# A change to a kernel

A Trainium2 kernel in raw Bass. Each change is traced through the code before it is run; then its result is given, and at the end why.

## The inputs

From the reference program:

~~~python
kernel_name = 'mk_gps_d1_gnn_r8_8b9cd9'
~~~

The reference program's inputs, by name, type and shape:

~~~text
x: float32 [6250, 512]
src: int32 [100000]
dst: int32 [100000]
L0_gnn_W_self: float32 [512, 512]
L0_gnn_W_neigh: float32 [512, 512]
L0_gnn_bias: float32 [512]
L0_gnn_gamma: float32 [512]
L0_gnn_beta: float32 [512]
L0_mix_w_qkv: float32 [1536, 512]
L0_mix_w_out: float32 [512, 512]
L0_mix_b_out: float32 [512]
L0_ffn_gate_w: float32 [8, 512]
L0_ffn_gate_b: float32 [8]
L0_ffn_sw1: float32 [2, 256, 512]
L0_ffn_sb1: float32 [2, 256]
L0_ffn_sw2: float32 [2, 512, 256]
L0_ffn_sb2: float32 [2, 512]
L0_ffn_rw1: float32 [8, 256, 512]
L0_ffn_rb1: float32 [8, 256]
L0_ffn_rw2: float32 [8, 512, 256]
L0_ffn_rb2: float32 [8, 512]
~~~

## The kernel

This version passes the check below. Parts that the changes do not touch are left out, as marked.

~~~python
from contextlib import ExitStack
import concourse.bass as bass
from concourse import mybir
ALU = mybir.AluOpType
ACT = mybir.ActivationFunctionType
AX_X = mybir.AxisListType.X
F32 = mybir.dt.float32
F16 = mybir.dt.float16
I32 = mybir.dt.int32
U32 = mybir.dt.uint32
RMAX = bass.bass_isa.ReduceOp.max
N, D = 6250, 512
E_EDGES = 100000
T = 125
NT = N // T
G = 2
NG = NT // G
GT = G * T
# ... lines 19 to 24 left out
NS = 2
FC = (NS + NE) * FE // 128
CH = 256
# ... lines 28 to 33 stand in the diff
EPS = 1e-5
XS = 2048.0
QS = 16384.0
KVQ, SN, W1, W2, GW, HB, MH = range(7)
PER2 = FC // KC
# ... lines 39 to 45 stand in the diff
    yd = nc.dram_tensor("yd", [MAXS * CH, D], F32).ap()
    with ExitStack() as ctx:
        def sb(name, shape, dt):
            return ctx.enter_context(nc.sbuf_tensor(name, shape, dt))
        names = """
# ... lines 51 to 56 left out
            k_ps k_neg v_ps k_exp k_relu v_sb kf ksum_add ctx_ps
            ksum_ps m_ps ctx_sb ksum_sb kinv_set beta_set mf_set mf_max mh_all mh_scale mh_hi mh_done
            xt_in xg_in q_ps q_neg q_exp q_relu q_phi q_u den_ps q_den q_rec q_hat q_hi q_lo
# ... lines 60 to 68 stand in the diff
            return [sem[name + "0"], sem[name + "1"]]
        Wsn = sb("Wsn", [128, 2, 8, D], F16)
        Wq = sb("Wq", [128, 2, KC, D], F16)
# ... lines 72 to 87 left out
        iota_i = sb("iota_i", [128, T], I32)
        iota_f = sb("iota_f", [128, T], F32)
        iota_e = sb("iota_e", [128, NE], F32)
        ebuf = [sb(f"ebuf{j}", [128, 2 * SLOTS], I32) for j in range(G)]
# ... lines 92 to 95 left out
        after = ohs[0:T, 0:2 * 3 * 2 * NT].bitcast(F32).rearrange("p (r n) -> p r n", r=3)
# ... lines 97 to 103 left out
        sv = sb("sv", [128, 8], F32)
        S_KV, S_Q, S_H, S_W1, S_W2, S_G, S_ATT = range(7)
        ksum = sb("ksum", [128, KC], F32)
        kinv = sb("kinv", [128, KC], F32)
        sched = sb("sched", [1, 2, 64], I32)
# ... lines 109 to 116 left out
        gi = sb("gi", [T, 2, 8], U32)
# ... lines 118 to 123 left out
        before = sb("before", [T, NE], F16)
        place = sb("place", [T, 2, NE], F32)
        placed = sb("placed", [T, 2, 2, NE], F32)
        posf = sb("posf", [T, 2, 2], F32)
        posi = sb("posi", [T, 2, 2], I32)
# ... lines 129 to 137 stand in the diff
        idx = sb("idx", [128, 2], I32)
        sched2 = sb("sched2", [T, 16], I32)
        RING = SLOTS * 2 * D // 2
        region1 = sb("region1", [128, RING], F32)
        ring = region1[:, :].bitcast(F16).rearrange("p (s n) -> p s n", s=SLOTS)
        at = [0]
        def carve(region, n, dt=F32, parts=128):
            words = n if dt == F32 else n // 2
            v = region[0:parts, at[0]:at[0] + words]
            at[0] += words
            assert at[0] <= region.shape[1]
            return v if dt == F32 else v.bitcast(dt)
        xa = [carve(region1, D, parts=T) for _ in range(2)]
        xn = [carve(region1, D, parts=T) for _ in range(2)]
        tab = [carve(region1, 2 * D, F16, T) for _ in range(2)]
        xT = carve(region1, 2 * KC * GT, F16).rearrange("p (s k n) -> p s k n", s=2, k=KC)
        ke = [carve(region1, D, parts=T) for _ in range(2)]
        kr = [carve(region1, D, parts=T) for _ in range(2)]
        kf = [carve(region1, D, parts=T) for _ in range(2)]
        vf = [carve(region1, D, parts=T) for _ in range(2)]
        kacc = carve(region1, D, parts=T)
        at[0] = 0
        tg = carve(region1, 2 * 2 * D, F16).rearrange("p (c n) -> p c n", c=2)
        tTc = carve(region1, 2 * KC * CH, F16).rearrange("p (s k n) -> p s k n", s=2, k=KC)
        gelc = carve(region1, 2 * CH).rearrange("p (c n) -> p c n", c=2)
# ... lines 163 to 168 stand in the diff
        WoutT = carve(region2, KC * D).rearrange("p (k n) -> p k n", k=KC)
        ctxT = carve(region2, KC * 128).rearrange("p (k n) -> p k n", k=KC)
        Mf = carve(region2, KC * D).rearrange("p (k n) -> p k n", k=KC)
        cnt = carve(region2, 64)
        thr = carve(region2, 64)
        row = carve(region2, 8 * 64, parts=1).rearrange("p (r n) -> p r n", r=8)
        tri = carve(region2, 128)
        d_f = carve(region2, EC)
        junk = carve(region2, EC)
        at[0] = 0
        d_i = carve(region2, EC).bitcast(I32)
        n_i = carve(region2, EC).bitcast(I32)
        at[0] = 0
        xg = carve(region2, G * D, parts=T).rearrange("p (j n) -> p j n", j=G)
        xTg = carve(region2, 2 * KC * GT, F16).rearrange("p (s k n) -> p s k n", s=2, k=KC)
        qe = carve(region2, KC * GT).rearrange("p (k n) -> p k n", k=KC)
        hh = carve(region2, G * D)
        qr = hh[:, 0:KC * GT].rearrange("p (k n) -> p k n", k=KC)
        hh = hh[0:T, :].rearrange("p (j n) -> p j n", j=G)
        qh = carve(region2, 2 * KC * GT, F16).rearrange("p (s k n) -> p s k n", s=2, k=KC)
        mean = carve(region2, G * D, parts=T).rearrange("p (j n) -> p j n", j=G)
# ... lines 190 to 204 stand in the diff
            return bank[b][:, 0:2 * GT].rearrange("p (c n) -> p c n", c=2)
        def four(b):
            return bank[b][:, 0:KC * T].rearrange("p (c n) -> p c n", c=KC)
        def parts16(b, n):
            return bank[b][:, :].bitcast(F16).rearrange("p (s k n) -> p s k n", s=2, k=KC)[:, :, :, 0:n]
        def both(j):
            return slice(j * T, (j + 1) * T)
# ... lines 212 to 219 left out
        waiting.append(region1[:, 3 * 2048:3 * 2048 + HID])
        wlist = [(w_kv, region1[:, 0:2 * 2048], Wkv.rearrange("p s k n -> p s (k n)"), KVQ, "kvq_in"),
                 (w_q, region1[:, 2 * 2048:3 * 2048], Wq[:].rearrange("p s k n -> p s (k n)"), KVQ, "kvq_in"),
                 (w_sn, region2[:, 4096:8192], Wsn[:].rearrange("p s k n -> p s (k n)"), SN, "sn_in")]
# ... lines 224 to 229 left out
        def three(ps, xh, xl, wh, wl, first, last):
            wmm(ps, xh, wh, start=first, stop=False)
            wmm(ps, xh, wl, start=False, stop=False)
            return wmm(ps, xl, wh, start=False, stop=last)
        def past(i):
            return not isinstance(i, int) or i > 0
# ... lines 236 to 239 left out
        def _(sp):
# ... lines 241 to 245 left out
            for r, t in enumerate((bias_bc, gamma_bc, beta_bc)):
                sp.dma_start(t[:], rows[r:r + 1, :].partition_broadcast(128)).then_inc(sem["rows_in"], 16)
# ... lines 248 to 253 left out
            sp.dma_start(Mf[0:T, 0, :], rows[3:4, :].partition_broadcast(T)).then_inc(sem["wout_in"], 16)
            def nodes(i):
                for j in range(G):
                    if past(i):
                        sp.wait_ge(sem["ln_out"], 2 * i + j - 1)
                    sp.dma_start(xa[j], x[bass.ds(i * GT + j * T, T), :]).then_inc(pair("x_in")[j], 16)
# ... lines 260 to 262 left out
            def edge_steps(g, j):
# ... lines 264 to 266 left out
                hi = sp.value_load(sched[0:1, 1, bass.ds(t + 1, 1)], min_val=1, max_val=4000)
                with sp.Fori(lo, hi) as r:
                    later = (r - lo + 63) // 64 & 1
                    halves, rows = sp.to_reg(r + 1), sp.to_reg(later * r + 1)
                    sp.wait_ge(sem["agg_half"], halves)
                    sp.wait_ge(sem["ring_in"], rows)
                    off = nc.s_assert_within((first + (r - lo) * SPAN) * 2, 0, 2 * E_EDGES,
                                              skip_runtime_bounds_check_because="a tile has edges / SPAN steps, rounded up")
                    sp.dma_start(ebuf[j][:], edges[bass.ds(off, 2 * SPAN)].rearrange("(p q) -> p q", p=128)).then_inc(sem["e_in"], 16)
            sp.wait_ge(sem["sched_set"], 1)
            edge_steps(0, 0)
            for j in range(G):
                sp.wait_ge(pair("tab_out")[j], 16 * NG)
            sp.wait_ge(sem["xt_out"], 16 * NG)
            sp.wait_ge(sem["m_ps"], KC)
            def load_xt(i):
                if past(i):
                    sp.wait_ge(sem["h_ps"], 2 * i)
                sp.dma_start(xTg.rearrange("p s k n -> p (s k n)"), xnt[bass.ds(i, 1), :, :].rearrange("a p n -> (a p) n")).then_inc(sem["xt_in"], 16)
            def load_x(i):
                if past(i):
                    sp.wait_ge(sem["h_res"], 2 * i)
# ... lines 289 to 295 stand in the diff
                sp.dma_start(table2[bass.ds(i * GT, GT), :].rearrange("(j p) n -> p j n", j=G), tab2).then_inc(sem["rows2_out"], 16)
                sp.wait_ge(sem["tt_sb"], 2 * i + 2)
                sp.dma_start(x2t[bass.ds(i, 1), :, :].rearrange("a p n -> (a p) n"), tT.rearrange("p s k n -> p (s k n)")).then_inc(sem["x2t_out"], 16)
            def group(i, prev, nxt):
# ... lines 300 to 304 left out
                    store_normalised(prev)
                if nxt is not None:
                    load_xt(nxt)
                    load_x(nxt)
                store_x2(i)
            edge_steps(0, 1)
            load_xt(0)
            load_x(0)
            group(0, None, 1)
            with sp.Fori(1, NG - 1) as i:
                group(i, i - 1, i + 1)
            group(NG - 1, NG - 2, None)
            store_normalised(NG - 1)
            sp.wait_ge(sem["agg_end"], NT)
            for e in range(NE):
                sp.dma_start(b2bc[:, e, :], b_2[e:e + 1, :].partition_broadcast(128)).then_inc(sem["b2_in"], 16)
            sp.wait_ge(sem["sched2_set"], 1)
            sp.wait_ge(sem["scat"], 64 * NG)
            for e in range(NE):
# ... lines 324 to 327 left out
                with sp.Fori(lo if e else 1, hi) as r:
# ... lines 329 to 331 left out
                    sp.dma_start(idx[:], slots[bass.ds(off, CH), :].rearrange("(p c) o -> p (c o)", p=128)).then_inc(sem["ix_in"], 16)
            sp.wait_ge(sem["x2_out"], 16 * NG)
            sp.wait_ge(sem["rows2_out"], 16 * NG)
            sp.wait_ge(sem["x2t_out"], 16 * NG)
            for k in range(NS):
                sp.dma_start(sb2[:, k, :], b_2[NE + k:NE + k + 1, :].partition_broadcast(T)).then_inc(sem["sb2_in"], 16)
            def load_turned(i, b, used=True):
# ... lines 339 to 368 stand in the diff
            pool.memset(blk[:], 0.0).then_inc(sem["ident_set"], 1)
            pool.wait_ge(sem["ident_set"], 2)
# ... lines 371 to 381 left out
            pool.iota(tok[:], [[T, 2]], base=-GT, channel_multiplier=1).then_inc(sem["ident_set"], 1)
            pool.wait_ge(sem["disp_set"], 1)
            pool.dma_start(slots.rearrange("(p c) o -> p (c o)", p=128), no_nodes).then_inc(sem["slots_out"], 16)
            pool.wait_ge(sem["mx_all"], 1)
            pool.partition_all_reduce(ma[:, 0:6], mg[:, 0:6], 128, RMAX).then_inc(sem["mx_all"], 1)
            def tabs(i):
# ... lines 388 to 390 left out
                for j in range(G):
                    pool.wait_ge(sem["xn_lo"], 2 * i + j + 1)
                    pool.dma_start(table[bass.ds(i * GT + j * T, T), :], tab[j]).then_inc(pair("tab_out")[j], 16)
# ... lines 394 to 398 left out
            def xt_store(i):
                for j in range(G):
                    pool.wait_ge(sem["xt_lo"], 2 * i + j + 1)
                pool.dma_start(xnt[bass.ds(i, 1), :, :].rearrange("a p n -> (a p) n"), xT.rearrange("p s k n -> p (s k n)")).then_inc(sem["xt_out"], 16)
            pool.wait_ge(sem["w_conv_hi"], NW + 1)
            pool.wait_ge(sem["w_conv_lo"], NW + 1)
            pool.dma_start(yd[MINS * CH:MAXS * CH, :].rearrange("(p r) (h n) -> p (r h) n", p=128, h=2),
                           no_nodes.bitcast(F32)[:, None, 0:D // 2].broadcast_to([128, (MAXS - MINS) * CH // 128 * 2, D // 2])).then_inc(sem["slots_out"], 16)
# ... lines 407 to 414 left out
            for j in range(G):
                pool.wait_ge(pair("tab_out")[j], 16 * NG)
# ... lines 417 to 419 left out
            def gathers(g, j):
# ... lines 421 to 423 left out
                with pool.Fori(lo, hi) as r:
# ... lines 425 to 428 left out
                    for s in range(SPLIT):
                        pool.indirect_dma_start(
                            out=ring[:, s, :], out_offset=None, in_=table,
                            in_offset=bass.IndirectOffsetOnAxis(ap=ebuf[j][:, 2 * s:2 * s + 1].bitcast(U32), axis=0),
# ... lines 433 to 435 left out
                    for s in range(SPLIT, SLOTS):
                        pool.indirect_dma_start(
                            out=ring[:, s, :], out_offset=None, in_=table,
                            in_offset=bass.IndirectOffsetOnAxis(ap=ebuf[j][:, 2 * s:2 * s + 1].bitcast(U32), axis=0),
                        ).then_inc(sem["gathered_b"], 16)
            def dispatch(i):
# ... lines 442 to 444 left out
                for j in range(G):
                    for k in range(2):
# ... lines 447 to 449 left out
                        ).then_inc(sem["scat"], 16)
            def residual(i):
                pool.wait_ge(sem["xg_in"], 16 * (i + 1))
                pool.tensor_tensor(xg, xg, beta_bc[0:T, None, :].broadcast_to([T, G, D]), ALU.add).then_inc(sem["xb"], 1)
# ... lines 454 to 458 left out
            pool.wait_ge(sem["slots_out"], 32)
# ... lines 460 to 475 left out
            pool.wait_ge(sem["agg_end"], NT)
            pool.wait_ge(sem["rows2_out"], 16 * NG)
            def rows_of(r):
# ... lines 479 to 482 left out
                for c in range(2):
                    pool.indirect_dma_start(
                        out=tg[:, c, :], out_offset=None, in_=table2,
                        in_offset=bass.IndirectOffsetOnAxis(ap=idx[:, c:c + 1].bitcast(U32), axis=0),
                    ).then_inc(sem["g_in"], 16)
            pool.wait_ge(sem["sched2_set"], 1)
# ... lines 489 to 491 left out
            with pool.Fori(1, total) as r:
# ... lines 493 to 497 left out
            all_out = pool.to_reg(total * 16 + 16)
            pool.wait_ge(sem["consts"], 1)
# ... lines 500 to 524 stand in the diff
            for n in order:
                _, held, dst, grp, _ = wlist[n]
                if n > FF:
# ... lines 528 to 531 left out
            def hi(i):
                for j in range(G):
                    act.wait_ge(sem["ln_out"], 2 * i + j + 1)
                    if past(i):
                        act.wait_ge(pair("tab_out")[j], 16 * i)
                    act.activation(tab[j][:, 0:D], xn[j], ACT.Copy).then_inc(sem["xn_hi"], 1)
            def features(i):
                for j in range(G):
# ... lines 540 to 542 left out
                    act.activation(kr[j], bank[2 + j][0:T, :], ACT.Relu, scale=sv[0:T, S_KV:S_KV + 1]).then_inc(sem["k_relu"], 1)
# ... lines 544 to 546 left out
                    act.activation(vf[j], bank[4 + j][0:T, :], ACT.Copy, scale=sv[0:T, S_KV:S_KV + 1]).then_inc(sem["v_sb"], 1)
            def hi_t(i):
                for j in range(G):
# ... lines 550 to 554 left out
                    act.activation(xT[:, 0, :, both(j)], four(j), ACT.Copy).then_inc(sem["xt_hi"], 1)
# ... lines 556 to 568 left out
            def split_normalised(i):
                for j in range(G):
                    act.wait_ge(sem["tn_sb"], 2 * i + j + 1)
                    if past(i):
                        act.wait_ge(sem["rows2_out"], 16 * i)
# ... lines 574 to 580 left out
                        act.wait_ge(sem["x2t_out"], 16 * i)
# ... lines 582 to 630 left out
            act.wait_ge(sem["sched2_set"], 1)
# ... lines 632 to 667 left out
                    act.wait_ge(sem["d_f1"], 2 * i + e + 1)
                    if past(i):
                        act.wait_ge(sem["d_lo"], 2 * i + e - 1)
# ... lines 671 to 673 left out
                                       scale=sv[:, S_W1:S_W1 + 1]).then_inc(sem["d_gelu"], 1)
                    act.wait_ge(sem["d_gelu"], 4 * i + 2 * e + 2)
                    if past(i):
                        act.wait_ge(sem["d_f2"], 2 * i)
                    act.activation(hTd[e][:, 0], geld[e], ACT.Copy, scale=sg[:, HB:HB + 1]).then_inc(sem["d_hi"], 1)
            act.wait_ge(sem["x2_out"], 16 * NG)
            act.wait_ge(sem["rows2_out"], 16 * NG)
            act.wait_ge(sem["x2t_out"], 16 * NG)
# ... lines 682 to 685 left out
        def _(pe):
# ... lines 687 to 693 left out
            def turn(i):
                for j in range(G):
# ... lines 696 to 698 left out
                    for k in range(KC):
                        last = pe.transpose(four(j)[:, k, :], xn[j][:, k * 128:(k + 1) * 128], ident[0:T, 0:T])
                    last.then_inc(sem["xt_ps"], 1)
            def keys_values(i):
                for j in range(G):
# ... lines 704 to 707 left out
                    for b, done, used in ((2, "k_ps", "k_relu"), (4, "v_ps", "v_sb")):
# ... lines 709 to 711 left out
                        for k in range(KC):
                            last = three(bank[b + j][0:T, :], xT[:, 0, k, both(j)], xT[:, 1, k, both(j)],
                                         Wkv[:, 0, k, w0:w0 + D], Wkv[:, 1, k, w0:w0 + D], k == 0, k == KC - 1)
                        last.then_inc(sem[done], 1)
            def context(i):
                for j in range(G):
                    pe.wait_ge(sem["kf"], 2 * i + j + 1)
                    pe.wait_ge(sem["v_sb"], 2 * i + j + 1)
                    for p in range(KC):
                        c = slice(128 * p, 128 * p + 128)
                        last = wmm(bank[6][:, c], vf[j][:, c], kf[j][:, c], start=False, stop=False, skip_group_check=True)
# ... lines 723 to 737 left out
            for p in range(KC):
                last = wmm(bank[7][:, p:p + 1], kacc[:, 128 * p:128 * p + 128], ones[0:T, :], start=(p == 0), stop=True, skip_group_check=True)
# ... lines 740 to 744 left out
            def aggregate(g, j):
# ... lines 746 to 752 left out
                with pe.Fori(lo, hi) as r:
# ... lines 754 to 756 left out
                    for s in range(SLOTS):
                        if s == SPLIT:
                            pe.wait_ge(sem["gathered_b"], (r + 1) * (16 * (SLOTS - SPLIT)))
                        for part in range(2):
                            last = wmm(bank[6][0:T, :], oh[:, s, :], ring[:, s, part * D:(part + 1) * D],
# ... lines 762 to 768 left out
            def turn_normalised(i):
                for j in range(G):
# ... lines 771 to 773 left out
                    for part in range(2):
                        for k in range(KC):
                            c = part * D + k * 128
                            last = pe.transpose(parts16(j, T)[:, part, k, :], tab2[:, j, c:c + 128], ident16[0:T, 0:T])
                    last.then_inc(sem["tt_ps"], 1)
            def gate(i):
                pe.wait_ge(sem["tt_sb"], 2 * i + 2)
                for j in range(G):
                    for k in range(KC):
                        last = three(bank[2][0:T, 8 * j:8 + 8 * j], tT[:, 0, k, both(j)], tT[:, 1, k, both(j)],
                                     Wg[:, 0, k, :], Wg[:, 1, k, :], k == 0, k == KC - 1)
                    last.then_inc(sem["gate_ps"], 1)
            def places(i):
                pe.wait_ge(sem["gate_dve"], GATE_STEPS * i + 9)
                for j in range(G):
# ... lines 789 to 792 left out
                    last = wmm(ps, ones16w[0:T, 0:T], before[:], start=False, stop=True)
                last.then_inc(sem["pos_ps"], 1)
            def group(i, prev, nxt):
# ... lines 796 to 798 left out
                for c in range(KC):
                    for k in range(KC):
# ... lines 801 to 804 left out
                        last = wmm(ps, Wq[:, 1, k, f], xTg[:, 0, k, :], start=False, stop=(k == KC - 1))
# ... lines 806 to 809 left out
                for j in range(G):
                    pe.wait_ge(sem["mean_sb"], 2 * i + j + 1)
                    for k in range(KC):
                        last = pe.transpose(four(2 + j)[:, k, :], mean[:, j, k * 128:(k + 1) * 128], ident[0:T, 0:T])
                    last.then_inc(sem["mt_ps"], 1)
                for j in range(G):
# ... lines 816 to 822 left out
                    for k in range(KC):
                        last = three(bank[4 + j][0:T, :], mT[:, 0, k, both(j)], mT[:, 1, k, both(j)],
                                     Wsn[:, 0, KC + k, :], Wsn[:, 1, KC + k, :], False, k == KC - 1)
                    last.then_inc(sem["h_ps"], 1)
                    if j == 0:
# ... lines 828 to 830 left out
                        for c in range(2):
                            pe.wait_ge(sem["q_u"], 4 * i + 2 * c + 2)
                            for k in range(2):
                                last = wmm(two(c)[:, k, :], blk[:], qe[:, 2 * c + k, :], start=True, stop=True)
# ... lines 835 to 843 left out
                for j in range(G):
                    for k in range(KC):
                        last = three(bank[j][0:T, :], qh[:, 0, k, both(j)], qh[:, 1, k, both(j)],
# ... lines 847 to 867 left out
            wmm(bank[2][0:T, 0:NE], ones16w[0:T, 0:T], before[:], start=True, stop=True).then_inc(sem["cnt_ps"], 1)
            pe.wait_ge(sem["sched2_set"], 1)
            def turn_rows(r):
# ... lines 871 to 874 left out
                for c in range(2):
                    for part in range(2):
                        for k in range(KC):
                            f = part * D + k * 128
                            last = pe.transpose(parts16(2 + c, 128)[:, part, k, :], tg[:, c, f:f + 128], ident16[:, :])
                    last.then_inc(sem["ct_ps"], 1)
            def hidden(e, r):
# ... lines 882 to 885 left out
                for c in range(2):
                    f = slice(256 * (NS + e) + 128 * c, 256 * (NS + e) + 128 * c + 128)
                    ps = bank[0][:, c * CH:(c + 1) * CH]
                    for k in range(KC):
                        wmm(ps, w1(0, k, f), tTc[:, 0, k, :], start=(k == 0), stop=False)
                        wmm(ps, w1(0, k, f), tTc[:, 1, k, :], start=False, stop=False)
                        last = wmm(ps, w1(1, k, f), tTc[:, 0, k, :], start=False, stop=(k == KC - 1))
                last.then_inc(sem["ch_ps"], 1)
            def project(e, n):
                pe.wait_ge(sem["c_hi"], n)
                pe.wait_ge(sem["c_lo"], n)
                for j in range(2):
                    pe.wait_ge(sem["y_sb"], 2 * n + j)
                    for c in range(2):
                        f = 2 * (NS + e) + c
                        m = slice(128 * j, 128 * j + 128)
                        last = three(bank[4 + j][:, :], hTc[:, 0, c, m], hTc[:, 1, c, m],
                                     w2(0, f), w2(1, f), c == 0, c == 1)
                    last.then_inc(sem["cp_ps"], 1)
            turn_rows(0)
            for e in range(NE):
# ... lines 907 to 912 left out
                with pe.Fori(lo + 1, hi) as r:
                    hidden(e, r)
                    turn_rows(r + 1)
                    project(e, r)
# ... lines 917 to 923 stand in the diff
                    f = slice(256 * e + 128 * c, 256 * e + 128 * c + 128)
                    ps = two(e)[:, c, :]
                    for k in range(KC):
                        wmm(ps, w1(0, k, f), tTd[b][:, 0, k, :], start=(k == 0), stop=False)
# ... lines 928 to 942 stand in the diff
            last_rows = pe.value_load(sched2[0:1, NE:NE + 1], min_val=2 * NE, max_val=400)
            pe.wait_ge(sem["ct_act"], last_rows + 1)
            pe.wait_ge(sem["ct_dve"], last_rows + 1)
# ... lines 946 to 966 stand in the diff
            dve.tensor_copy(iota_e[:], iota_f[:, 0:NE]).then_inc(sem["iota_set"], 1)
            dve.wait_ge(sem["iota_set"], 2)
            ts(eoff[:], iota_e[:], float(CAP), None, ALU.mult).then_inc(sem["disp_set"], 1)
            dve.wait_ge(sem["ident_set"], 9)
            dve.tensor_copy(ident16[:], ident[:]).then_inc(sem["disp_set"], 1)
            dve.tensor_copy(tri16[:], tri[:]).then_inc(sem["disp_set"], 1)
            ts(thr[:, 0:NT + 1], iota_f[:, 0:NT + 1], float(T), None, ALU.mult).then_inc(sem["iota_set"], 1)
# ... lines 974 to 978 left out
            tt(junk[0:EP, :], d_i[0:EP, :], n_i[0:EP, :], ALU.is_gt).then_inc(sem["edge_viol"], 1)
# ... lines 980 to 982 left out
            for n, (_, held, _, grp, loaded) in enumerate(wlist):
# ... lines 984 to 998 left out
            def scales(c0, c1, sm, n):
                ts(ma[:, c0:c1], ma[:, c0:c1], 2.0 ** -40, None, ALU.max).then_inc(sm, 1)
                dve.wait_ge(sm, n + 1)
                ts(mp[:, c0:c1].bitcast(I32), ma[:, c0:c1].bitcast(I32), 0x7F800000, None, ALU.bitwise_and).then_inc(sm, 1)
                dve.wait_ge(sm, n + 2)
                ts(sg[:, c0:c1].bitcast(I32), mp[:, c0:c1].bitcast(I32), -1.0, float((127 + 14 + 127) << 23), ALU.mult, ALU.add).then_inc(sm, 1)
                dve.wait_ge(sm, n + 3)
                ts(si[:, c0:c1].bitcast(I32), sg[:, c0:c1].bitcast(I32), -1.0, float(254 << 23), ALU.mult, ALU.add).then_inc(sm, 1)
                dve.wait_ge(sm, n + 4)
            stt(ma[:, HB:HB + 1], ma[:, W1:W1 + 1], 512.0, ma[:, HB:HB + 1], ALU.mult, ALU.add).then_inc(sem["mx_scale"], 1)
            dve.wait_ge(sem["mx_scale"], 1)
            scales(0, 6, sem["mx_scale"], 1)
            for col, grp, f in ((S_KV, KVQ, 1 / XS), (S_Q, KVQ, 1 / (8 * XS)), (S_H, SN, 1 / XS), (S_W1, W1, 1 / XS), (S_G, GW, 1 / XS)):
                ts(sv[:, col:col + 1], si[:, grp:grp + 1], f, None, ALU.mult).then_inc(sem["mx_scale"], 1)
            tt(sv[:, S_W2:S_W2 + 1], si[:, W2:W2 + 1], si[:, HB:HB + 1], ALU.mult).then_inc(sem["mx_scale"], 1)
            for step, n in enumerate(order):
                _, held, dst, grp, _ = wlist[n]
# ... lines 1016 to 1117 left out
            while d < NT + 1:
                dve.wait_ge(sem["edge_step"], n)
                dve.tensor_copy(b[:, 0:d], a[:, 0:d]).then_inc(sem["edge_step"], 1)
                tt(b[:, d:NT + 1], a[:, d:NT + 1], a[:, 0:NT + 1 - d], ALU.add).then_inc(sem["edge_step"], 1)
                a, b, d, n = b, a, 2 * d, n + 2
            dve.wait_ge(sem["edge_step"], n)
            dve.tensor_copy(sched[:, 1, 0:NT + 1], a[:, 0:NT + 1]).then_inc(sem["edge_step"], 1)
            dve.wait_ge(sem["edge_step"], n + 1)
            dve.tensor_copy(sched[:, 0, 0:NT], ST[:, 0:NT]).then_inc(sem["sched_set"], 1)
            def onehots(g, j):
# ... lines 1128 to 1133 left out
                with dve.Fori(lo, hi) as r:
                    dve.wait_ge(sem["e_in"], (r + 1) * 16)
                    dve.wait_ge(sem["agg_ps"], r + 1)
                    tt(oh, iota_f[:, None, :].broadcast_to([128, SLOTS, T]),
                       ebuf[j][:, 1:2 * SLOTS:2][:, :, None].broadcast_to([128, SLOTS, T]), ALU.is_equal).then_inc(sem["onehot"], 1)
# ... lines 1139 to 1147 left out
            tt(beta_bc[0:T, :], beta_bc[0:T, :], Mf[0:T, 0, :], ALU.add).then_inc(sem["beta_set"], 1)
# ... lines 1149 to 1160 left out
            dve.wait_ge(sem["disp_set"], 4)
            dve.wait_ge(sem["slots_out"], 32)
# ... lines 1163 to 1165 left out
            scales(MH, MH + 1, sem["mh_scale"], 0)
            ts(sv[:, S_ATT:S_ATT + 1], si[:, MH:MH + 1], 1 / QS, None, ALU.mult).then_inc(sem["mh_scale"], 1)
            dve.wait_ge(sem["mh_hi"], 1)
            stt(Mh[:, 1].rearrange("p k n -> p (k n)"), Mf.rearrange("p k n -> p (k n)"), sg[:, MH:MH + 1],
                Mh[:, 0].rearrange("p k n -> p (k n)"), ALU.mult, ALU.subtract).then_inc(sem["mh_done"], 1)
            dve.wait_ge(sem["mh_done"], 1)
            def means(g, j):
                dve.wait_ge(sem["agg_end"], 2 * g + j + 1)
                ts(dg[:, j, 0:1], bank[7][0:T, 0:1], 1.0, None, ALU.max).then_inc(sem["deg_step"], 1)
                dve.wait_ge(sem["deg_step"], 4 * g + 2 * j + 1)
                dve.reciprocal(dg[:, j, 1:2], dg[:, j, 0:1]).then_inc(sem["deg_step"], 1)
                dve.wait_ge(sem["deg_step"], 4 * g + 2 * j + 2)
# ... lines 1178 to 1180 left out
            def split_normalised(i):
                for j in range(G):
                    dve.wait_ge(sem["tn_hi"], 2 * i + j + 1)
                    tt(tab2[:, j, D:2 * D], tn[:, j, :], tab2[:, j, 0:D], ALU.subtract).then_inc(sem["tn_lo"], 1)
            def gate(i):
                done, base = sem["gate_dve"], GATE_STEPS * i
                dve.wait_ge(sem["gate_ps"], 2 * i + 2)
                stt(gl[:], bank[2][0:T, 0:16].rearrange("p (j e) -> p j e", j=G), sv[0:T, S_G:S_G + 1],
                    gateb_bc[0:T, None, :].broadcast_to([T, G, NE]), ALU.mult, ALU.add).then_inc(done, 1)
# ... lines 1190 to 1203 left out
                tt(choice[:], iota_e[0:T, None, None, :].broadcast_to([T, G, 2, NE]),
                   gif[:, :, :, None].broadcast_to([T, G, 2, NE]), ALU.is_equal).then_inc(done, 1)
                dve.wait_ge(done, base + 8)
                tt(chosen[:], choice[:, :, 0, :], choice[:, :, 1, :], ALU.add).then_inc(done, 1)
# ... lines 1208 to 1210 left out
                tt(wk[:, bass.ds(2 * i, 2), :], ew[:], gs[:, :, 2:3].broadcast_to([T, G, 2]), ALU.mult).then_inc(done, 1)
            def places(i):
                done, base = sem["gate_dve"], GATE_STEPS * i
                dve.wait_ge(sem["pos_ps"], i + 1)
                tt(place[:], bank[3][0:T, 0:16].rearrange("p (j e) -> p j e", j=G),
                   eoff[0:T, None, :].broadcast_to([T, G, NE]), ALU.add).then_inc(done, 1)
                dve.wait_ge(done, base + 12)
                tt(placed[:], choice[:], place[:, :, None, :].broadcast_to([T, G, 2, NE]), ALU.mult).then_inc(done, 1)
# ... lines 1219 to 1221 left out
                if past(i):
                    dve.wait_ge(sem["scat"], 64 * i)
# ... lines 1224 to 1281 left out
                        dve.wait_ge(sem["x2_out"], 16 * i)
# ... lines 1283 to 1306 left out
            stepped = sem["cnt_step"]
            dve.wait_ge(sem["agg_end"], NT)
            dve.wait_ge(sem["cnt_ps"], 1)
# ... lines 1310 to 1321 left out
            for e in range(1, NE):
# ... lines 1323 to 1325 left out
                tt(P2, P2, P1, ALU.add).then_inc(stepped, 1)
                n += 2
            a, b, d = KA, KB, 1
            while d < NE + 1:
                dve.wait_ge(stepped, n)
                dve.tensor_copy(b[:, 0:d], a[:, 0:d]).then_inc(stepped, 1)
                tt(b[:, d:NE + 1], a[:, d:NE + 1], a[:, 0:NE + 1 - d], ALU.add).then_inc(stepped, 1)
                a, b, d, n = b, a, 2 * d, n + 2
            dve.wait_ge(stepped, n)
            dve.tensor_copy(pos[:].rearrange("p t k -> p (t k)"), P2).then_inc(sem["yd_pos"], 1)
            dve.tensor_copy(sched2[:, 0:NE + 1], a[:, 0:NE + 1]).then_inc(sem["sched2_set"], 1)
            dve.wait_ge(sem["agg_end"], NT)
            dve.wait_ge(sem["b2_in"], 16 * NE)
            dve.wait_ge(sem["sched2_set"], 1)
# ... lines 1340 to 1344 left out
            def made(e, n):
                for j in range(2):
                    dve.wait_ge(sem["cp_ps"], 2 * n + j)
                    dve.wait_ge(sem["y_st"], n * 16)
                    stt(ysb[:, j, :], bank[4 + j][:, :], sv[:, S_W2:S_W2 + 1], b2bc[:, e, :], ALU.mult, ALU.add).then_inc(sem["y_sb"], 1)
            def low(r):
                dve.wait_ge(sem["c_hi"], r + 1)
                stt(hTc[:, 1], gelc, sg[:, HB:HB + 1], hTc[:, 0], ALU.mult, ALU.subtract).then_inc(sem["c_lo"], 1)
            turned_rows(0)
            for e in range(NE):
# ... lines 1355 to 1360 left out
                with dve.Fori(lo + 1, hi) as r:
                    turned_rows(r + 1)
                    made(e, r)
                    low(r)
            made(NE - 1, hi)
# ... lines 1366 to 1393 stand in the diff
    import numpy as np
    import concourse.bacc as bacc
# ... lines 1396 to 1401 left out
    dst = np.concatenate([a["dst"], np.full(SPAN, N, np.int32)]).astype(np.int32)
# ... lines 1403 to 1429 left out
~~~

## The check

Each version is built for the chip and then run in the instruction-level simulator with its race detector on. The run must end, and the outputs must be finite and agree with the reference within bounds. A version can fail by a data race, a semaphore race, a deadlock, NaN or inf, wrong values, a read of memory that it has not written, or a refusal by the build. The simulator fills memory that was never written with NaN and refuses most reads of bytes that still belong to an earlier tile.

## Change 1, to the kernel above

~~~diff
--- before.py
+++ after.py
@@ -28,6 +28,7 @@
 CAP = -(-N // CH) * CH
 MINS = -(-2 * N // CH)
 MAXS = 2 * N // CH + 2 * NE
+T16 = T // 16 * 16
 SPLIT = 9
 NEWTON = 3
 HID = (NS + NE) * FE
@@ -39,7 +40,7 @@
 def gps_layer_kernel(nc, x, edges, dst_flat, w_kv, w_q, w_sn, w_out, w_gate, w_1, w_2, b_1, b_2, rows, gate_b, out):
     table = nc.dram_tensor("table", [N, 2 * D], F16).ap()
     xnt = nc.dram_tensor("xnt", [NG, 128, 2 * KC * GT], F16).ap()
-    x2d = nc.dram_tensor("x2d", [N, D], F32).ap()
+    x2d = nc.dram_tensor("x2d", [NG, 128, G * D], F32).ap()
     table2 = nc.dram_tensor("table2", [N, 2 * D], F16).ap()
     x2t = nc.dram_tensor("x2t", [NG, 128, 2 * KC * GT], F16).ap()
     slots = nc.dram_tensor("slots", [NE * CAP, 1], I32).ap()
@@ -60,9 +61,9 @@
             e_in gathered_a gathered_b onehot onehot_cnt deg_step ring_in agg_half agg_ps agg_end mean_sb
             mt_ps mt_hi mt_lo h_ps h_sb h_step h_gam h_res xb att_ps x2_sb z_step
             tn_sb tn_hi tn_lo tt_ps tt_sb gate_ps gate_dve gate_exp pos_ps
-            rows2_out x2t_out x2_out scat slots_out disp_set yd_pos cnt_ps cnt_step sched2_set
+            rows2_out x2t_out x2_out scat slots_out disp_set yd_pos pos_set cnt_ps cnt_step sched2_set
             b2_in ix_in g_in ct_ps ct_act ct_dve ch_ps c_gelu c_hi c_lo cp_ps y_sb y_st
-            sb2_in sb2_sum dt_in0 dt_in1 dx_in yi_set yg_in d_f1 d_gelu d_hi d_lo d_f2 d_y d_res d_out
+            sb2_in sb2_sum dt_in0 dt_in1 dx_in0 dx_in1 yi_set yg_in0 yg_in1 d_f1 d_gelu d_hi d_lo d_f2 d_y d_res d_out0 d_out1
         """.split()
         sem = {n: ctx.enter_context(nc.semaphore(n)) for n in names}
         def pair(name):
@@ -129,9 +130,10 @@
         tok = sb("tok", [T, 2], I32)
         eoff = sb("eoff", [128, NE], F32)
         wk = sb("wk", [T, NT, 2], F32)
-        pos = sb("pos", [T, NT, 2], I32)
-        yi = sb("yi", [T, 4], I32)
-        wcur = sb("wcur", [T, 4], F32)
+        pos_all = sb("pos_all", [128, NT, 2], I32)
+        pos = pos_all[0:T]
+        yi = [sb(f"yi{b}", [128, 4], I32) for b in range(2)]
+        wcur = [sb(f"wcur{b}", [T, 4], F32) for b in range(2)]
         tri16 = sb("tri16", [128, 128], F16)
         ident16 = sb("ident16", [128, 128], F16)
         ones16w = sb("ones16w", [128, 128], F16)
@@ -163,6 +165,9 @@
         hTc = carve(region1, 2 * 2 * CH, F16).rearrange("p (s c n) -> p s c n", s=2, c=2)
         ysb = carve(region1, 2 * D).rearrange("p (c n) -> p c n", c=2)
         b2bc = carve(region1, NE * D).rearrange("p (e n) -> p e n", e=NE)
+        at[0] = 0
+        yr = [carve(region1, G * 2 * D).rearrange("p (j k n) -> p j k n", j=G, k=2) for _ in range(2)]
+        res = [carve(region1, G * D).rearrange("p (j n) -> p j n", j=G) for _ in range(2)]
         region2 = sb("region2", [128, 11168], F32)
         at[0] = 0
         Wkv = carve(region2, 2 * KC * 2 * D, F16).rearrange("p (s k n) -> p s k n", s=2, k=KC)
@@ -190,15 +195,14 @@
         tn = carve(region2, G * D, parts=T).rearrange("p (j n) -> p j n", j=G)
         tab2 = carve(region2, 2 * G * D, F16, T).rearrange("p (j n) -> p j n", j=G)
         tT = carve(region2, 2 * KC * GT, F16).rearrange("p (s k n) -> p s k n", s=2, k=KC)
-        x2 = carve(region2, G * D, parts=T).rearrange("p (j n) -> p j n", j=G)
+        x2_all = carve(region2, G * D).rearrange("p (j n) -> p j n", j=G)
+        x2 = x2_all[0:T]
         mT = carve(region2, 2 * KC * GT, F16).rearrange("p (s k n) -> p s k n", s=2, k=KC)
         at[0] = 0
         tTd = [carve(region2, 2 * KC * GT, F16).rearrange("p (s k n) -> p s k n", s=2, k=KC) for _ in range(2)]
         geld = [carve(region2, 2 * GT).rearrange("p (c n) -> p c n", c=2) for _ in range(NS)]
         hTd = [carve(region2, 2 * 2 * GT, F16).rearrange("p (s c n) -> p s c n", s=2, c=2) for _ in range(NS)]
-        acc = carve(region2, G * D, parts=T).rearrange("p (j n) -> p j n", j=G)
-        yr = carve(region2, G * 2 * D, parts=T).rearrange("p (j k n) -> p j k n", j=G, k=2)
-        res = carve(region2, G * D, parts=T).rearrange("p (j n) -> p j n", j=G)
+        acc = [carve(region2, G * D).rearrange("p (j n) -> p j n", j=G) for _ in range(2)]
         sb2 = carve(region2, 2 * D, parts=T).rearrange("p (j n) -> p j n", j=2)
         bank = [ctx.enter_context(nc.psum_tensor(f"bank{b}", [128, 512], F32)) for b in range(8)]
         def two(b):
@@ -289,7 +293,7 @@
                 sp.dma_start(xg, x[bass.ds(i * GT, GT), :].rearrange("(j p) n -> p j n", j=G)).then_inc(sem["xg_in"], 16)
             def store_x2(i):
                 sp.wait_ge(sem["x2_sb"], 2 * i + 2)
-                sp.dma_start(x2d[bass.ds(i * GT, GT), :].rearrange("(j p) n -> p j n", j=G), x2).then_inc(sem["x2_out"], 16)
+                sp.dma_start(x2d[bass.ds(i, 1), :, :].rearrange("a p n -> (a p) n"), x2_all.rearrange("p j n -> p (j n)")).then_inc(sem["x2_out"], 16)
             def store_normalised(i):
                 sp.wait_ge(sem["tn_hi"], 2 * i + 2)
                 sp.wait_ge(sem["tn_lo"], 2 * i + 2)
@@ -339,30 +343,30 @@
                 if used:
                     sp.wait_ge(sem["d_f1"], 2 * i - 2)
                 sp.dma_start(tTd[b].rearrange("p s k n -> p (s k n)"), x2t[bass.ds(i, 1), :, :].rearrange("a p n -> (a p) n")).then_inc(pair("dt_in")[b], 16)
-            def loads(i):
-                if past(i):
-                    sp.wait_ge(sem["d_res"], 2 * i)
-                sp.dma_start(acc, x2d[bass.ds(i * GT, GT), :].rearrange("(j p) n -> p j n", j=G)).then_inc(sem["dx_in"], 16)
-            def store(i):
+            def load_x2(i, b, used=True):
+                if used:
+                    sp.wait_ge(sem["d_res"], 2 * i - 2)
+                sp.dma_start(acc[b].rearrange("p j n -> p (j n)"), x2d[bass.ds(i, 1), :, :].rearrange("a p n -> (a p) n")).then_inc(pair("dx_in")[b], 16)
+            def store(i, b):
                 sp.wait_ge(sem["d_res"], 2 * i + 2)
-                sp.dma_start(out[bass.ds(i * GT, GT), :].rearrange("(j p) n -> p j n", j=G), res).then_inc(sem["d_out"], 16)
-            load_turned(0, 0, False)
-            loads(0)
-            load_turned(1, 1, False)
+                rows = out[bass.ds(i * GT, GT), :].rearrange("(j p) n -> p j n", j=G)
+                sp.dma_start(rows[0:T16], res[b][0:T16]).then_inc(pair("d_out")[b], 16)
+                sp.dma_start(rows[T16:T], res[b][T16:T]).then_inc(pair("d_out")[b], 16)
+            for b in range(2):
+                load_turned(b, b, False)
+                load_x2(b, b, False)
             with sp.Fori(0, (NG - 3) // 2) as m:
-                load_turned(2 * m + 2, 0)
-                loads(2 * m + 1)
-                store(2 * m)
-                load_turned(2 * m + 3, 1)
-                loads(2 * m + 2)
-                store(2 * m + 1)
+                for b in range(2):
+                    store(2 * m + b, b)
+                    load_x2(2 * m + b + 2, b)
+                    load_turned(2 * m + b + 2, b)
+            store(NG - 3, 0)
+            load_x2(NG - 1, 0)
             load_turned(NG - 1, 0)
-            loads(NG - 2)
-            store(NG - 3)
-            loads(NG - 1)
-            store(NG - 2)
-            store(NG - 1)
-            sp.wait_ge(sem["d_out"], 16 * NG)
+            store(NG - 2, 1)
+            store(NG - 1, 0)
+            sp.wait_ge(sem["d_out0"], 32 * (NG // 2 + 1))
+            sp.wait_ge(sem["d_out1"], 32 * (NG // 2))
         @block.gpsimd
         def _(pool):
             pool.memset(ident[:], 0.0).then_inc(sem["ident_set"], 1)
@@ -500,25 +504,28 @@
             pool.wait_ge(sem["y_st"], all_out)
             pool.wait_ge(sem["x2_out"], 16 * NG)
             pool.wait_ge(sem["x2t_out"], 16 * NG)
-            def chosen_rows(i):
-                if past(i):
-                    pool.wait_ge(sem["yg_in"], 64 * i)
-                    pool.wait_ge(sem["d_y"], 4 * i)
-                pool.tensor_copy(yi[:], pos[:, bass.ds(2 * i, 2), :].rearrange("p j k -> p (j k)")).then_inc(sem["yi_set"], 1)
-                pool.tensor_copy(wcur[:], wk[:, bass.ds(2 * i, 2), :].rearrange("p j k -> p (j k)")).then_inc(sem["yi_set"], 1)
+            def chosen_rows(i, b, used=True):
+                if used:
+                    pool.wait_ge(sem["d_y"], 4 * i - 4)
+                pool.tensor_copy(yi[b][:], pos_all[:, bass.ds(2 * i, 2), :].rearrange("p j k -> p (j k)")).then_inc(sem["yi_set"], 1)
+                pool.tensor_copy(wcur[b][:], wk[:, bass.ds(2 * i, 2), :].rearrange("p j k -> p (j k)")).then_inc(sem["yi_set"], 1)
                 slots_in = of(pool, 2 * i + 2)
                 pool.wait_ge(sem["consts"], 1)
                 pool.wait_ge(sem["yi_set"], slots_in)
                 for j in range(G):
                     for k in range(2):
                         pool.indirect_dma_start(
-                            out=yr[:, j, k, :], out_offset=None, in_=yd,
-                            in_offset=bass.IndirectOffsetOnAxis(ap=yi[:, 2 * j + k:2 * j + k + 1].bitcast(U32), axis=0),
-                        ).then_inc(sem["yg_in"], 16)
+                            out=yr[b][:, j, k, :], out_offset=None, in_=yd,
+                            in_offset=bass.IndirectOffsetOnAxis(ap=yi[b][:, 2 * j + k:2 * j + k + 1].bitcast(U32), axis=0),
+                        ).then_inc(pair("yg_in")[b], 16)
+            pool.wait_ge(sem["pos_set"], 1)
             pool.wait_ge(sem["yd_pos"], 1)
-            chosen_rows(0)
-            with pool.Fori(1, NG) as i:
-                chosen_rows(i)
+            chosen_rows(0, 0, False)
+            chosen_rows(1, 1, False)
+            with pool.Fori(1, NG // 2) as m:
+                for b in range(2):
+                    chosen_rows(2 * m + b, b)
+            chosen_rows(NG - 1, 0)
         @block.scalar
         def _(act):
             act.wait_ge(sem["mx_scale"], 5)
@@ -917,7 +924,7 @@
             project(NE - 1, hi)
             def hidden_shared(i, b, e):
                 if e == 0:
-                    pe.wait_ge(pair("dt_in")[b], 8 * (i + 2) if b == 0 else 8 * (i + 1))
+                    pe.wait_ge(pair("dt_in")[b], 8 * (i - b) + 16)
                 if past(i):
                     pe.wait_ge(sem["d_gelu"], 4 * i - 2 + 2 * e)
                 for c in range(2):
@@ -928,15 +935,15 @@
                         wmm(ps, w1(0, k, f), tTd[b][:, 1, k, :], start=False, stop=False)
                         last = wmm(ps, w1(1, k, f), tTd[b][:, 0, k, :], start=False, stop=(k == KC - 1))
                 last.then_inc(sem["d_f1"], 1)
-            def project_shared(i, e):
+            def project_shared(i, b, e):
                 pe.wait_ge(sem["d_hi"], 2 * i + e + 1)
                 pe.wait_ge(sem["d_lo"], 2 * i + e + 1)
                 for j in range(G):
                     if past(i) and e == 0:
-                        pe.wait_ge(sem["d_res"], 2 * i + j - 1)
+                        pe.wait_ge(sem["d_res"], 2 * i - 2)
                     for c in range(2):
                         f = 2 * e + c
-                        last = three(bank[2 + j][0:T, :], hTd[e][:, 0, c, both(j)], hTd[e][:, 1, c, both(j)],
+                        last = three(bank[2 + 2 * b + j][0:T, :], hTd[e][:, 0, c, both(j)], hTd[e][:, 1, c, both(j)],
                                      w2(0, f), w2(1, f), f == 0, f == 2 * NS - 1)
                     if e == NS - 1:
                         last.then_inc(sem["d_f2"], 1)
@@ -946,21 +953,31 @@
             pe.wait_ge(sem["c_gelu"], 2 * last_rows)
             hidden_shared(0, 0, 0)
             hidden_shared(0, 0, 1)
-            project_shared(0, 0)
-            with pe.Fori(0, (NG - 1) // 2) as m:
-                for b in (1, 0):
-                    i = 2 * m + 2 - b
+            project_shared(0, 0, 0)
+            hidden_shared(1, 1, 0)
+            project_shared(0, 0, 1)
+            hidden_shared(1, 1, 1)
+            project_shared(1, 1, 0)
+            with pe.Fori(1, NG // 2) as m:
+                for b in range(2):
+                    i = 2 * m + b
                     hidden_shared(i, b, 0)
-                    project_shared(i - 1, 1)
+                    project_shared(i - 1, 1 - b, 1)
                     hidden_shared(i, b, 1)
-                    project_shared(i, 0)
-            project_shared(NG - 1, 1)
+                    project_shared(i, b, 0)
+            hidden_shared(NG - 1, 0, 0)
+            project_shared(NG - 2, 1, 1)
+            hidden_shared(NG - 1, 0, 1)
+            project_shared(NG - 1, 0, 0)
+            project_shared(NG - 1, 0, 1)
         @block.vector
         def _(dve):
             tt, ts, stt = dve.tensor_tensor, dve.tensor_scalar, dve.scalar_tensor_tensor
             for t, v in ((ones, 1.0), (ones16, 1.0), (half, -0.5), (tiny, 1e-8), (zeros16, 0.0), (ones16w, 1.0), (mx, 0.0), (before, 0.0)):
                 dve.memset(t[:], v).then_inc(sem["consts"], 1)
             dve.memset(no_nodes, 0).then_inc(sem["disp_set"], 1)
+            dve.memset(pos_all[:], 0).then_inc(sem["pos_set"], 1)
+            dve.wait_ge(sem["pos_set"], 1)
             dve.wait_ge(sem["ident_set"], 6)
             dve.tensor_copy(iota_f[:], iota_i[:]).then_inc(sem["iota_set"], 1)
             dve.wait_ge(sem["iota_set"], 1)
@@ -1366,28 +1383,32 @@
             dve.wait_ge(sem["sb2_in"], 32)
             tt(sb2[:, 0, :], sb2[:, 0, :], sb2[:, 1, :], ALU.add).then_inc(sem["sb2_sum"], 1)
             dve.wait_ge(sem["sb2_sum"], 1)
-            def combine(i):
+            def combine(i, b):
                 for e in range(NS):
                     dve.wait_ge(sem["d_hi"], 2 * i + e + 1)
                     stt(hTd[e][:, 1], geld[e], sg[:, HB:HB + 1], hTd[e][:, 0], ALU.mult, ALU.subtract).then_inc(sem["d_lo"], 1)
-                dve.wait_ge(sem["dx_in"], 16 * (i + 1))
-                tt(acc, acc, sb2[:, 0:1, :].broadcast_to([T, G, D]), ALU.add).then_inc(sem["sb2_sum"], 1)
-                dve.wait_ge(sem["yg_in"], 64 * (i + 1))
+                x2b = acc[b][0:T]
+                dve.wait_ge(pair("dx_in")[b], 8 * (i - b) + 16)
+                tt(x2b, x2b, sb2[:, 0:1, :].broadcast_to([T, G, D]), ALU.add).then_inc(sem["sb2_sum"], 1)
+                dve.wait_ge(pair("yg_in")[b], 32 * (i - b) + 64)
                 dve.wait_ge(sem["sb2_sum"], i + 2)
                 for k in range(2):
                     for j in range(G):
                         if k:
                             dve.wait_ge(sem["d_y"], 4 * i + j + 1)
-                        stt(acc[:, j, :], yr[:, j, k, :], wcur[:, 2 * j + k:2 * j + k + 1], acc[:, j, :], ALU.mult, ALU.add).then_inc(sem["d_y"], 1)
+                        stt(x2b[:, j, :], yr[b][0:T, j, k, :], wcur[b][:, 2 * j + k:2 * j + k + 1], x2b[:, j, :], ALU.mult, ALU.add).then_inc(sem["d_y"], 1)
                 for j in range(G):
                     dve.wait_ge(sem["d_y"], 4 * i + 3 + j)
                     dve.wait_ge(sem["d_f2"], 2 * i + j + 1)
-                    if past(i):
-                        dve.wait_ge(sem["d_out"], 16 * i)
-                    stt(res[:, j, :], bank[2 + j][0:T, :], sv[0:T, S_W2:S_W2 + 1], acc[:, j, :], ALU.mult, ALU.add).then_inc(sem["d_res"], 1)
-            combine(0)
-            with dve.Fori(1, NG) as i:
-                combine(i)
+                    if past(i - b):
+                        dve.wait_ge(pair("d_out")[b], 16 * (i - b))
+                    stt(res[b][0:T, j, :], bank[2 + 2 * b + j][0:T, :], sv[0:T, S_W2:S_W2 + 1], x2b[:, j, :], ALU.mult, ALU.add).then_inc(sem["d_res"], 1)
+            combine(0, 0)
+            combine(1, 1)
+            with dve.Fori(1, NG // 2) as m:
+                for b in range(2):
+                    combine(2 * m + b, b)
+            combine(NG - 1, 0)
 GATE_STEPS = 19
 NORM_STEPS = 6 + 3 * NEWTON
 def kernel(**inputs):
~~~

### Trace

1. Hunks in order.
 - `T16 = T // 16 * 16` = 112.
 - `x2d` becomes [25, 128, 1024].
 - New semaphores: `pos_set`, and per-parity `dx_in`, `yg_in`, `d_out`.
 - `pos_all` has 128 rows and `pos` is its first 125; `yi` and `wcur` are doubled.
 - `yr` and `res` move to region1, doubled. `x2_all` has 128 rows; `acc` is doubled in region2, and `sb2` shifts.
 - SP: `store_x2`; `load_x2` and `store` by parity.
 - Pool: `chosen_rows(i, b)`.
 - PE: `dt_in` count, banks 2 to 5 by parity, new loop.
 - DVE: `pos_all` memset, `combine(i, b)`.
 Here NT = 50 and NG = 25.

2. Space. The new region1 carve is 2·2048 + 2·1024 = 6144 words, below the 8680 already carved there (1024 xa, 1024 xn, 1024 tab, 1000 xT, 4096 for ke to vf, 512 kacc). In region2, tTd takes 0–2000, geld 2000–3000, hTd 3000–4000, acc 4000–6048, sb2 6048–7072. x2_all sits at 9120–10144 and mT ends at 11144, under 11168. All fits.

3. SP trips. The prologue loads 0 and 1. The loop has 11 trips: m=0 stores 0, 1 and loads 2, 3; m=10 stores 20, 21 and loads 22, 23. The tail stores 22, loads 24, stores 23, 24. Every group is loaded and stored once. `load_x2(2,0)` waits `d_res` ≥ 2, both halves of group 0, so acc[0] is free; `load_x2(24,0)` waits 46 = 2·23, group 22. `load_turned(3,1)` waits `d_f1` ≥ 4, both hidden passes of group 1. These counts match.

4. Is `d_out` consistent with two DMAs per store? Each store adds 32. `combine(2,0)` waits 16·2 = 32, `combine(3,1)` waits 32, `combine(24,0)` waits 384 = 12·32. The final waits are 32·13 and 32·12, equal to the 13 even and 12 odd stores. Can a later store fill an earlier count? `store(2,0)` waits `d_res` ≥ 6, which comes after group 2's `d_out` wait, so no. Row slices 0:112 and 112:125 cover the tile.

5. Loads on PE and DVE. `8 * (i - b) + 16` gives 16 for 0 and 1, 32 for 2 and 3, 208 = 13·16 for 24. `yg_in` is four gathers of 16, and `32 * (i - b) + 64` gives 64, 64, 128, 128. Each demands the whole sum, and the next fill of that parity is issued only after `d_res` or `d_y` shows the previous one consumed.

6. Pool reuse. The removed wait `yg_in` ≥ 64·i protected yi while gathers read it. Now `chosen_rows(2,0)` waits `d_y` ≥ 4, and those four increments follow DVE's own `yg_in` wait, so gathers of group 0 have landed and yr[0], wcur[0] are read. For i=1, `used=False` is right since set 1 is fresh. `yi_set` reaches 2i+2 before the gathers.

7. Gathers now use 128 indices. Rows 125–127 of `pos_all` are zeroed by `dve.memset(pos_all[:], 0)`, with `pool.wait_ge(sem["pos_set"], 1)` in front of the reads; row 0 of yd is in bounds and was stored before `y_st` reached `all_out`. DVE waits `pos_set` itself, which also orders the later write of `pos`.

8. PE deadlock walk. Order: hidden(0,·), project(0,0), hidden(1,0), project(0,1), hidden(1,1), project(1,0). hidden(1,0) needs `d_gelu` ≥ 2 and dt_in1 = 16, both independent of combine(0)'s end. project(0,1) makes `d_f2` = 2, letting combine(0) finish and ACT's group 1 `d_hi` go. project(1,0) waits `d_lo` ≥ 3 from combine(1), which follows combine(0), already fed. The loop runs m=1..11, groups 2..23, with project(i−1, 1−b, 1) between; the tail does 24. `d_res` ≥ 2i−2 at i=1 is 0, trivially met. No cycle.

9. PSUM. project(2) starts banks 2, 3 after `d_res` ≥ 2, the reads of group 0. Banks 4, 5 are new here: does `made(NE - 1, hi)` finish reading before project(1,1,0) writes? The chain is `y_sb`, the y store, `y_st` ≥ `all_out` on Pool, gathers, `yg_in0` in combine(0), then `d_lo` = 3 from combine(1). The store of ysb is in left-out lines, but the stt itself precedes those on the in-order DVE. Group starts `f == 0` hit a bank alone, hidden uses banks 0, 1. No collision.

10. Region1 reuse. yr[0] covers tg and tTc, yr[1] covers gelc, hTc and ysb, res covers part of b2bc. Pool issues the gathers after `all_out`; the last project waits `c_hi` and `c_lo` and follows the transposes and hidden matmuls in PE order. b2bc's reader is DVE's stt in `made`, whose `y_sb` leads through the y store and `all_out` to the gathers that combine waits for before it writes res. The exact placement of ACT's turned rows is left out and does not show a conflict.

11. Region2 reuse. acc[1] at 5024–6048 lies on qh's end and on mean, sb2 on mean's end and tn. SP waits `x2_out`, `rows2_out`, `x2t_out` in full first; x2 depends on attention and the h matmuls that consumed mean and qh, and rows2 on both tn readers. Closed by those three waits.

12. `store_x2` now reads `x2_all` on 128 partitions, while x2 is written on 0–124. Were partitions 125–127 of words 9120–10144 ever written? Printed names there: `row` (partition 0 only, up to 9344), tri (9344–9472, all partitions), d_f (probably EP rows). The diff adds no memset for it, unlike `pos_all`. Staging pieces listed in the left-out lines could also cover these words. If not, NaN padding travels by plain DMA to x2d and back to acc rows 125–127. Does anything compute on it? `x2b = acc[b][0:T]` and `res[b][0:T]` exclude it, and `store` writes only rows below T. It cannot reach `out`; whether the copy alone is refused cannot be settled from the printed lines.

13. DVE RAW: `sb2_sum` ≥ i+2, `d_y` 4i+j+1 and 4i+3+j remain as counted, with acc and res per parity. Operands are all on partitions starting at 0, so no quadrant mismatch arises; gpsimd touches only SBUF.

14. Weighing: all counts, reuse waits and the PE pipeline close. The riskiest new access is the 128-row read of `x2_all`, whose padding is discarded by `x2b = acc[b][0:T]`; a refusal for unwritten memory is the main remaining doubt. The forecast is a pass.

Verdict before the run: it passes the check (chance of passing: 70 in 100).

### Result

The version read memory that it had not written, or went out of bounds.

~~~text
RuntimeError: Attempt to read data for sbuf tensor region2 (id: 75) accessed memory that's partially uninitialized
~~~

## Trying a fix

Step 12 found it: the message's partially uninitialized `region2` (id 75) fits `store_x2`'s read of `x2_all`, words 9120 to 10144, whose partitions 125 to 127 nothing printed fills. A repair must write that padding once, before the first x2; a `[0:T]` store would give up the 128-partition copy.

~~~diff
--- before.py
+++ after.py
@@ -1187,4 +1187,6 @@
                 Mh[:, 0].rearrange("p k n -> p (k n)"), ALU.mult, ALU.subtract).then_inc(sem["mh_done"], 1)
             dve.wait_ge(sem["mh_done"], 1)
+            dve.memset(x2_all[96:128], 0.0).then_inc(sem["pos_set"], 1)
+            dve.wait_ge(sem["pos_set"], 2)
             def means(g, j):
                 dve.wait_ge(sem["agg_end"], 2 * g + j + 1)
~~~

The memset fills partitions 96 to 127 before DVE's first x2 write, and DVE's wait for `pos_set` 2 puts it before `x2_sb`, hence before `store_x2`. Pool's wait for 1 stays safe, because the second increment follows the counted one. The risk is a left-out reader of `tri`, `d_f` or weight staging on those words that is not yet ordered before this point, or a later fault that the refusal hid, in region1 reuse or in the counts. Chance of passing: 77 in 100.

The patched version passed the check.

The pass confirms that defining the padding ends the refusal; the patched version was not run on a chip. The bytes become defined, with no part of the change given up. "nothing printed fills" is too wide: the printed copy from `tri[:]` shows words 9344 to 9472 already filled on all partitions. That the memset comes before the first x2 write rests on left-out lines. The padding rows could instead be zeroed elsewhere ahead of `store_x2`.

## Why change 1 failed

The rule comes from the check as stated: a version can fail by a read of memory that it has not written, and this DMA's read fails whatever becomes of the value. Before the change `x2` was carved with `parts=T` and stored as such, so the DMA took in only rows that the layer writes.

A chip would only copy stale bytes to `x2d` and back into `acc`; `x2b = acc[b][0:T]` and the stores of `rows[0:T16]` and `rows[T16:T]` never use them. Only the checker objects.

The trace in hindsight. Step 12 reached the place and left it open. It noted that "The diff adds no memset for it, unlike `pos_all`", and then closed on padding that cannot reach `out`, leaving unsettled whether the copy alone is refused. That the padding cannot reach `out` answers the chip's question, not the check's.

Its doubt about staging in left-out lines was fair, since the printed lines alone do not rule it out. But an access that is safe only if some unseen tenant filled its padding needs that tenant's write found, a write of its own or a narrower slice, and the trace had none of these for the whole padding.

Step 14 named "a refusal for unwritten memory" as the main remaining doubt, set it against the discarded padding, and still forecast a pass. The patched version's pass bears that doubt out. The counts of steps 3 to 5 hold.

To carry over. When a transfer is widened from the rows in use to all 128 partitions, find the write of every padding row before the first read; showing that the padding is discarded later does not satisfy a check on unwritten reads.
